# A change to a kernel

A Trainium2 kernel in raw Bass. Each change is traced through the code before it is run; then its result is given, and at the end why.

## The kernel

This version passes the check below. Parts that the changes do not touch are left out, as marked.

~~~python
from contextlib import ExitStack
import concourse.bass as bass
from concourse import mybir
F32 = mybir.dt.float32
BF16 = mybir.dt.bfloat16
F8 = mybir.dt.float8e4
I32 = mybir.dt.int32
ALU = mybir.AluOpType
ACT = mybir.ActivationFunctionType
X = mybir.AxisListType.X
P = 128
D = 32
G = 62
EC = P * G
HB = 98
NP = HB * P
BG = 14
# ... lines 18 to 21 left out
REC = D + 1
WIN = 256
YA = D + 1
# ... lines 25 to 32 left out
WHOLE = (P - 1) // 16 * 16
# ... lines 34 to 36 left out
        self.turn, self.slot = turn, slot
# ... lines 38 to 41 left out
        self.turn, self.place = turn, place
# ... lines 43 to 52 left out
        self.hs = slice(self.h0, self.h0 + self.n)
        self.across = slice(self.h0 * P, (self.h0 + self.n) * P)
    def ahead(self, k):
        past, place = divmod(self.place + k, self.per_turn)
# ... lines 57 to 64 left out
def build_program(nc, x, src, dst, edge_attr, edge_weight, eps, w1, b1, w2, b2, w_lin, w_src, w_tgt,
                  gate_bias, out):
    N = x.shape[0]
    E = src.shape[0]
    L = eps.shape[0]
    NCH = -(-E // EC)
# ... lines 71 to 76 left out
    NT = NP + 2 * P
    QUADS = E // (QUAD * TILE)
    TILES = QUAD * QUADS
    REST = N - (P - 1) * HB
# ... lines 81 to 86 left out
    w_dram = nc.dram_tensor("slot_weight", (NCH, P, HB), F32, kind="Internal").ap()
    x2p_dram = nc.dram_tensor("x2_parts", (NT, 3 * D), BF16, kind="Internal").ap()
# ... lines 89 to 92 left out
    with ExitStack() as ctx:
        def sb(name, shape, dt=F32, scope=ctx):
# ... lines 95 to 97 left out
        banks = ctx.enter_context(nc.psum_tensor("banks", [P, 8, BANK], F32))
        ident = sb("ident", [P, P])
        ident_bf = sb("ident_bf", [P, P], BF16)
        ones = sb("ones", [P, P])
        stack = sb("stack", [P, D])
# ... lines 103 to 106 left out
        eps_col = sb("eps_col", [P, 1])
# ... lines 108 to 110 left out
        xs = sb("xs", [P, HB, D])
        lodl = sb("lodl", [P, NCH, 2 * HB], BF16)
        stat = sb("stat", [P, HB])
# ... lines 114 to 126 left out
        earlier = sb("earlier", [P, G, P], BF16, sort)
# ... lines 128 to 151 left out
        before = sb("before", [P, 2, 31, HB, 2], BF16, sort)
# ... lines 153 to 156 left out
        parts = sb("parts", [P, HB, 3, D], BF16, mid)
        agg = sb("agg", [P, NT], F32, mid)
# ... lines 159 to 170 left out
        agg3 = sb("agg3", [P, NT], F32, late)
        w_all = sb("w_all", [P, NCH, HB], F32, late)
        parts3 = sb("parts3", [P, HB, 3, YA], BF16, late)
# ... lines 174 to 187 left out
        dis = sb("dis", [P, HB], F32, late)
# ... lines 189 to 232 left out
        rooms = (room01, room01, room23, room23)
        grid = banks[:, :, :].rearrange("p c n -> p (c n)")[:, 0:HB * D].rearrange("p (b f) -> p b f", f=D)
# ... lines 235 to 238 left out
        far_p = far(5, WIN, 1)
# ... lines 240 to 245 stand in the diff
            sem("lows_made"), sem("lows_turned"), sem("base_made"), sem("base_spread"))
# ... lines 247 to 265 left out
        added = {q: sem(f"added{q}") for q in (0, 1, 3)}
# ... lines 267 to 276 left out
        weights_in, pass_kept = sem("weights_in"), hot_t_made[3]
        turned = {q: sem(f"turned{q}") for q in (0, 1, 3)}
        params_cleared = {q: sem(f"params_cleared{q}") for q in (1, 2)}
        params_in = {q: sem(f"params_in{q}") for q in (1, 2)}
        tabled = sem("tabled")
        inner_made = {q: sem(f"inner_made{q}") for q in (1, 2)}
        inner_turned = {q: sem(f"inner_turned{q}") for q in (1, 2)}
        inner_copied = {q: sem(f"inner_copied{q}") for q in (1, 2)}
        hidden, rectified = sem("hidden"), sem("rectified")
        projected = {q: sem(f"projected{q}") for q in (1, 2)}
        evacuated = {q: sem(f"evacuated{q}") for q in (1, 2)}
        centred = [sem(f"centred{q}") for q in range(4)]
        rooted = [sem(f"rooted{q}") for q in range(4)]
        ready = [sem(f"ready{q}") for q in range(4)]
        stored = [sem(f"stored{q}") for q in range(4)]
# ... lines 292 to 313 left out
        def chunks(eng, first=0):
# ... lines 315 to 350 left out
        def node_view(table, cols):
            return table[0:NP, cols].rearrange("(l h) f -> l h f", h=HB)
# ... lines 353 to 357 left out
        def _(sp):
# ... lines 359 to 424 left out
            def load_params(layer):
                room = rooms[layer]
                if layer == 1:
                    sp.wait_ge(params_cleared[1], 2)
                    for q in range(4):
                        d = slice(q * D, (q + 1) * D)
                        sp.dma_start(room.w1_row[d, d], w1[last_layer, :, :]).then_inc(params_in[1], 16)
                        sp.dma_start(room.w2_row[d, d], w2[last_layer, :, :]).then_inc(params_in[1], 16)
                        sp.dma_start(room.b1_col[d, :], b1[last_layer, :].rearrange("(n a) -> n a", a=1)
                                     ).then_inc(params_in[1], 16)
                    sp.dma_start(room.b2_all, b2[last_layer:last_layer + 1, :].to_broadcast([P, D])
                                 ).then_inc(params_in[1], 16)
                    sp.dma_start(room.scale, row(eps)[:, last_layer:last_layer + 1].to_broadcast([P, 1])
                                 ).then_inc(params_in[1], 16)
                if layer == 2:
                    sp.wait_ge(params_cleared[2], 1)
                    for q in range(4):
                        d = slice(q * D, (q + 1) * D)
                        sp.dma_start(room.wt[d, 0, d], w_lin).then_inc(params_in[2], 16)
                    sp.dma_start(room.vec_src, row(w_src).to_broadcast([P, D])).then_inc(params_in[2], 16)
# ... lines 445 to 457 stand in the diff
                             .rearrange("c h r -> c (h r)").to_broadcast([P, BG * P])
# ... lines 459 to 462 left out
            def load_far(blk):
                sp.dma_start(dl_bc[:, blk.across],
# ... lines 465 to 476 left out
            def load_chunk(chunk, par):
                base = window_base(sp, chunk + 1)
                with nc.allow_non_contiguous_dma(reason="rows of four"):
                    sp.dma_start(b_win[:, par, :, :], bp_dram[bass.ds(base, WIN), :].rearrange(
                        "(a p) f -> p a f", p=P)).then_inc(chunk_in[1][par], 16)
            def fast():
# ... lines 483 to 494 stand in the diff
                for k in range(BPC):
                    load_dl(nth(k))
                for blk, more in by_pass():
# ... lines 498 to 500 left out
                    if more >= RING:
# ... lines 502 to 508 stand in the diff
                sp.wait_ge(near_out, 16 * BLOCKS)
# ... lines 510 to 537 left out
            def general():
                for layer in range(4):
                    sp.dma_start(z_dram.rearrange("(p a) q -> p a q", p=P),
                                 zeros[:, 0:REC].unsqueeze(1).to_broadcast([P, NT // P, REC])).then_inc(z_zeroed, 16)
                    load_tiles(layer)
                    sp.wait_ge(tiles_done, layer + 1)
                    sp.dma_start(rooms[layer].hs, node_view(z_dram, slice(0, D))).then_inc(z_back, 16)
                    if layer == 2:
                        with nc.allow_non_contiguous_dma(reason="one word per node"):
                            sp.dma_start(deg[:, :].unsqueeze(2), node_view(z_dram, slice(D, D + 1))
# ... lines 548 to 554 stand in the diff
                    if layer == 2:
                        sp.dma_start(node_view(y_dram, slice(0, D)), room23.hs).then_inc(stored[2], 16)
                        with nc.allow_non_contiguous_dma(reason="one word per node"):
                            sp.dma_start(node_view(y_dram, slice(D, D + 1)), room23.a.unsqueeze(2)
                                         ).then_inc(stored[2], 16)
                            sp.dma_start(node_view(y_dram, slice(D + 1, D + 2)), room23.b.unsqueeze(2)
                                         ).then_inc(stored[2], 16)
                        sp.wait_ge(stored[2], 48)
# ... lines 563 to 565 left out
        def _(pool):
            pool.memset(ident[:, :], 0.0).then_inc(made, 1)
# ... lines 568 to 611 left out
            def fast():
# ... lines 613 to 618 left out
            def general():
# ... lines 620 to 623 left out
                for layer in range(4):
                    table = general_tables[layer]
                    cols = table.shape[1]
                    half, past = layer // 2, 16 * QUADS * (layer % 2)
                    if layer:
                        pool.wait_ge(stored[layer - 1], 48 if layer == 3 else 16)
                    pool.wait_ge(z_zeroed, 16 * (layer + 1))
                    with pool.Fori(0, QUADS) as t:
                        wait_alone(pool, ends_in[layer], 32 * t + 32)
                        for j in range(QUAD):
# ... lines 634 to 644 left out
                            pool.indirect_dma_start(
                                out=z_dram, out_offset=bass.IndirectOffsetOnAxis(ap=gen.target, axis=0),
                                in_=gen.totals, in_offset=None, compute_op=ALU.add).then_inc(tile_out[half][j], 16)
                            wait_alone(pool, tile_out[half][j], 16 * t + (past + 16))
# ... lines 649 to 656 stand in the diff
            v.memset(src_n[96:P, NCH - 1, :], 1 << 21)
            dve.drain().then_inc(cleared, 1)
            v.memset(zeros[:, :], 0.0)
            v.memset(xs[:, :, :], 0.0)
            dve.drain().then_inc(cleared, 1)
            v.memset(eps_col[:, :], EPS)
            v.memset(windows[:, :], NP)
# ... lines 664 to 759 left out
            def split(parts_of, rest):
                for q in range(3):
                    v.tensor_copy(parts_of(q), rest)
                    dve.drain()
# ... lines 764 to 793 stand in the diff
                    v.tensor_scalar(dis[:, :], deg[:, :], 1.0, None, ALU.max)
                    dve.drain().then_inc(deg_made, 1)
                    dve.sem_inc(inner_made[2], 1)
                    dve.wait_ge(deg_rooted, 1)
# ... lines 798 to 860 stand in the diff
                ids = lodl[:, bass.ds(blk.chunk, 1), HB + blk.h0:HB + blk.h0 + blk.n].rearrange(
                    "p c (a t) -> p (c a) t", t=2)
                steps = iota_d[:, :, :] if q == 3 else far_d
                v.tensor_tensor(hot[:, blk.slot, 0:half], ids.unsqueeze(2).to_broadcast([P, half, WIN, 2]),
                                steps.unsqueeze(1).to_broadcast([P, half, WIN, 2]), ALU.is_equal
                                ).then_inc(hot_d_made[q], 1)
            def make_hot_t(q, blk):
# ... lines 868 to 872 left out
                v.tensor_tensor(by_two(hot_t[:, blk.slot, 0:blk.n * P]), by_two(lo_bc[:, blk.across]),
                                far_p.to_broadcast([P, blk.n * P // 2, 2]), ALU.is_equal).then_inc(hot_t_made[q], 1)
# ... lines 875 to 987 left out
            def sum_gated():
# ... lines 989 to 1023 left out
                dve.drain().then_inc(added[3], 1)
            def fast():
# ... lines 1026 to 1029 left out
                v.tensor_copy(room01.hs, xs[:, :, :])
                v.memset(agg[:, :], 0.0)
                dve.drain()
# ... lines 1033 to 1045 stand in the diff
                    dve.wait_ge(rows_out[slot], 16 * (TURNS + 1))
                dve.wait_ge(x_in, 32)
# ... lines 1048 to 1050 left out
                for layer in range(4):
                    half, past = layer // 2, 16 * QUADS * (layer % 2)
                    key = 0 if layer == 2 else 1
                    with dve.Fori(0, QUADS) as t:
                        for j in range(QUAD):
# ... lines 1056 to 1085 left out
                            if layer == 3:
# ... lines 1087 to 1090 left out
                                v.tensor_scalar(gen.msg[:, 0:D], gen.got[:, 0:D], gen.logit, None, ALU.mult)
                            dve.drain().then_inc(same_made, 1)
                            dve.wait_ge(tile_sum, number + 1)
                            v.tensor_copy(gen.totals, banks[0:TILE, 1, 0:REC])
# ... lines 1095 to 1101 stand in the diff
            s = nc.scalar
# ... lines 1103 to 1129 left out
            def copy_moved(c):
# ... lines 1131 to 1134 left out
                act.wait_ge(rows_out[c.slot], 16 * c.turn + 16)
                s.copy(rows_now[:, c.slot, :], banks[0:HB, 6, 0:2 * P]).then_inc(rows_copied, 1)
# ... lines 1137 to 1141 left out
            for c, last in chunks(act):
                if not last:
                    copy_prefixes(Chunk(c.turn + c.slot, 1 - c.slot))
# ... lines 1145 to 1153 stand in the diff
                def copy_rows(g):
                    act.wait_ge(inner_turned[layer], g + 1)
# ... lines 1156 to 1179 stand in the diff
                              .rearrange("c h r -> c (h r)").to_broadcast([P, blk.n * P])
# ... lines 1181 to 1259 left out
                    make_gate(blk)
# ... lines 1261 to 1276 stand in the diff
                        with act.Fori(0, TILES) as t:
                            act.wait_ge(gate_in, t + 1)
                            s.activation(gen.logit, gen.logit, ACT.Sigmoid).then_inc(gate_out, 1)
                    nodes(layer)
            fast_or_general(act, fast, general)
        @block.tensor
        def _(pe):
# ... lines 1284 to 1290 left out
            t.transpose(banks[0:NCH, 6, P:2 * P], high[:, :], ident[:, :]).then_inc(lows_turned, 1)
# ... lines 1292 to 1297 left out
            def count_before(c):
                pe.wait_ge(hot_h_made, c.number + 1)
                for g in range(G):
                    mm = t.matmul(banks[:, 0, 0:HB], band[:, P - 1 - g:2 * P - 1 - g], group_of(hot_h[:, c.slot], g),
                                  start=(g == 0), stop=(g == G - 1))
                mm.then_inc(grouped, 1)
                for k in range(FILLS):
# ... lines 1305 to 1307 left out
                    for j in range(4 if k < FILLS - 1 else 2):
                        g = 4 * k + j
                        sums = banks[:, 1 + k % 4, j * HB:(j + 1) * HB]
                        t.matmul(sums, below[:, :], group_of(hot_h[:, c.slot], g), start=True, stop=False)
                        mm = t.matmul(sums, earlier[:, g, :], in_group[:, :], start=False, stop=True)
                    mm.then_inc(prefixed, 1)
            def move(c):
                pe.wait_ge(moved_made, c.number + 1)
                for g in range(G):
                    mm = t.matmul(banks[:, 5, 0:2 * HB].rearrange("p (q h) -> p q h", q=2), group_of(hot_r, g),
                                  moved[:, :, g // 2, :, g % 2], start=(g == 0), stop=(g == G - 1))
                mm.then_inc(moved_done, 1)
                pe.wait_ge(lodl_made, c.number + 1)
                pe.wait_ge(rows_copied, c.number + 1)
                for q in (0, 1):
                    mm = t.matmul(banks[0:HB, 6, q * P:(q + 1) * P],
                                  lodl[:, bass.ds(c.number, 1), q * HB:(q + 1) * HB].rearrange("p c h -> p (c h)"),
                                  ident_bf[:, :], start=True, stop=True)
                mm.then_inc(rows_turned, 1)
            count_before(Chunk(0, 0))
            for c, last in chunks(pe):
                if not last:
                    count_before(Chunk(c.turn + c.slot, 1 - c.slot))
                move(c)
            pe.wait_ge(worst_made, 1)
# ... lines 1333 to 1384 stand in the diff
                         ).then_inc(summed[q], 2)
            def slots_of(blk, g):
                return slice(g * P, (g + 1) * P)
            def kept_of(blk, g):
                return slice((blk.h0 + g) * P, (blk.h0 + g + 1) * P)
            def sum_block(q, blk, rows, hot):
                pe.wait_ge(hot_d_made[q], blk.number + 1)
                if blk.b == 0:
                    pe.wait_ge(added[q], blk.chunk + 1)
                for g in range(blk.n):
                    mm = t.matmul(banks[0:3 * D, 6 + blk.par, 0:WIN], rows[:, g, :],
                                  hot[:, blk.slot, g // 2, :, g % 2], start=(blk.b == 0 and g == 0),
                                  stop=(blk.b == blk.per_chunk - 1 and g == blk.n - 1))
                mm.then_inc(summed[q], 1)
            def sum_sources():
                def gather(blk):
                    pe.wait_ge(hot_t_made[0], blk.number + 1)
                    for g in range(blk.n):
                        mm = t.matmul(banks[:, 2 * blk.slot + g // 5, 3 * D * (g % 5):3 * D * (g % 5 + 1)],
# ... lines 1404 to 1414 left out
            def sum_edges():
                def gather(blk):
                    pe.wait_ge(hot_t_made[1], blk.number + 1)
                    for g in range(BG):
                        for q in range(3):
                            mm = t.matmul(banks[:, blk.slot, D * g:D * g + D], hot_t[:, blk.slot, slots_of(blk, g)],
# ... lines 1421 to 1474 left out
            def sum_gated():
                def gather(blk):
# ... lines 1477 to 1479 left out
                    for g in range(BG):
# ... lines 1481 to 1484 left out
                        for k in (0, 1):
                            mm = t.matmul(banks[:, blk.third, at + YA:at + 36], hot_far[:, blk.b, k, slots_of(blk, g)],
                                          b_win[:, blk.par, k, 0:3], start=(k == 0), stop=(k == 1))
                    mm.then_inc(gathered[3], 1)
# ... lines 1489 to 1497 left out
            def fast():
# ... lines 1499 to 1517 stand in the diff
                        number = i + TILES * layer
                        pe.wait_ge(keys_made, number + 1)
                        t.matmul(banks[0:TILE, 0, 0:TILE], gen.wide, ident[0:TILE, 0:TILE], start=True, stop=True
                                 ).then_inc(keys_turned, 1)
                        pe.wait_ge(same_made, number + 1)
# ... lines 1523 to 1529 stand in the diff
def kernel(**inputs):
# ... lines 1531 to 1538 left out
        args.append(nc.dram_tensor(name, a.shape, mybir.dt.from_np(a.dtype), kind="ExternalInput").ap())
# ... lines 1540 to 1544 left out
~~~

## The check

Each version is built for the chip and then run in the instruction-level simulator with its race detector on. The run must end, and the outputs must be finite and agree with the reference within bounds. A version can fail by a data race, a semaphore race, a deadlock, NaN or inf, wrong values, a read of memory that it has not written, or a refusal by the build. The simulator fills memory that was never written with NaN and refuses most reads of bytes that still belong to an earlier tile.

## Change 1, to the kernel above

~~~diff
--- before.py
+++ after.py
@@ -240,6 +240,27 @@
         far_h, far_r = far(7, 0, HB), far(7, HB, P)
         far_lo, far_dl = far(7, HB + P, G // 2), far(7, HB + P + G // 2, G // 2)
         groups = [range(h, min(h + 4, HB)) for h in range(0, HB, 4)]
+        thirds, quarters = ((0, 32), (32, 64), (64, HB)), ((0, 24), (24, 48), (48, 72), (72, HB))
+        pieces = (thirds, quarters, thirds, thirds)
+        def groups_of(layer, k):
+            first, end = pieces[layer][k]
+            return range(first // 4, (end + 3) // 4)
+        def sums_at(layer, k):
+            first, end = pieces[layer][k]
+            if layer != 1:
+                return grid[:, first:end, :]
+            return banks[:, 2 * (k % 2):2 * (k % 2) + 2, :].rearrange("p c n -> p (c n)")[
+                :, 0:(end - first) * D].rearrange("p (b f) -> p b f", f=D)
+        def inner_at(layer, g):
+            if layer == 1:
+                return banks[:, 4, 0:P]
+            return banks[:, g % 2, 0:P]
+        def hidden_at(g):
+            return banks[:, 5, 0:P]
+        def projected_at(layer, g):
+            if layer == 1:
+                return banks[:, 6 + g % 2, 0:P]
+            return banks[:, 4 + g % 4, 0:P]
         made, numbered, src_in, dst_in, x_in, cleared = (sem("made"), sem("numbered"), sem("src_in"), sem("dst_in"),
                                                          sem("x_in"), sem("cleared"))
         lows_made, lows_turned, base_made, base_spread = (
@@ -445,13 +466,19 @@
                     sp.dma_start(room.vec_tgt, row(w_tgt).to_broadcast([P, D])).then_inc(params_in[2], 16)
                     sp.dma_start(room.bias, row(gate_bias).to_broadcast([P, 1])).then_inc(params_in[2], 16)
             def store_out():
-                sp.wait_ge(ready[3], 1)
-                for first, end in ((0, WHOLE), (WHOLE, P - 1)):
-                    sp.dma_start(out[first * HB:end * HB, :].rearrange("(l h) f -> l h f", h=HB), xs[first:end, :, :]
-                                 ).then_inc(stored[3], 16)
-                sp.dma_start(out[(P - 1) * HB:N, :].rearrange("(l h) f -> l h f", h=REST), xs[P - 1:P, 0:REST, :]
-                             ).then_inc(stored[3], 16)
-                sp.wait_ge(stored[3], 48)
+                stores = 0
+                for k, (a, b) in enumerate(pieces[3]):
+                    sp.wait_ge(ready[3], k + 1)
+                    for first, end in ((0, WHOLE), (WHOLE, P - 1)):
+                        sp.dma_start(out[first * HB:end * HB, :].rearrange("(l h) f -> l h f", h=HB)[:, a:b, :],
+                                     xs[first:end, a:b, :]).then_inc(stored[3], 16)
+                        stores += 16
+                    if a < REST:
+                        end = min(b, REST)
+                        sp.dma_start(out[(P - 1) * HB + a:(P - 1) * HB + end, :].rearrange("(l h) f -> l h f", h=end - a),
+                                     xs[P - 1:P, a:end, :]).then_inc(stored[3], 16)
+                        stores += 16
+                sp.wait_ge(stored[3], stores)
             def load_dl(blk):
                 sp.dma_start(dl_bc[:, room_of(blk)],
                              row_dram[blk.chunk:blk.chunk + 1, 1, blk.h0:blk.h0 + BG, :]
@@ -483,12 +510,14 @@
                 load_params(1)
                 for slot in (0, 1):
                     sp.wait_ge(w_out[slot], 16 * (TURNS + 1))
-                sp.wait_ge(turned[1], 1)
-                sp.dma_start(w_all[:, :, :], w_dram.rearrange("c p h -> p c h")).then_inc(weights_in, 16)
-                sp.wait_ge(ready[1], 1)
-                sp.dma_start(node_view(x2p_dram, slice(0, 3 * D)), parts[:, :, :, :].rearrange("p h q f -> p h (q f)")
-                             ).then_inc(stored[1], 16)
-                sp.wait_ge(stored[1], 16)
+                for k, (first, end) in enumerate(pieces[1]):
+                    if k == 2:
+                        sp.wait_ge(turned[1], len(pieces[1]))
+                        sp.dma_start(w_all[:, :, :], w_dram.rearrange("c p h -> p c h")).then_inc(weights_in, 16)
+                    sp.wait_ge(ready[1], k + 1)
+                    sp.dma_start(node_view(x2p_dram, slice(0, 3 * D))[:, first:end, :],
+                                 parts[:, first:end, :, :].rearrange("p h q f -> p h (q f)")).then_inc(stored[1], 16)
+                sp.wait_ge(stored[1], 16 * len(pieces[1]))
                 first = Block(0, 0)
                 for k in range(RING):
                     load_window(nth(k))
@@ -502,7 +531,7 @@
                         load_window(nth(blk.number + RING))
                     store_far(blk)
                 load_params(2)
-                sp.wait_ge(ready[2], 1)
+                sp.wait_ge(ready[2], len(pieces[2]))
                 with nc.allow_non_contiguous_dma(reason="rows of four"):
                     sp.dma_start(node_view(bp_dram, slice(0, 4)), room23.b_parts).then_inc(stored[2], 16)
                 sp.wait_ge(stored[2], 16)
@@ -548,7 +577,7 @@
                                          ).then_inc(z_back, 16)
                     load_params(layer)
                     if layer < 3:
-                        sp.wait_ge(ready[layer], 1)
+                        sp.wait_ge(ready[layer], len(pieces[layer]))
                     if layer < 2:
                         sp.dma_start(node_view(t_dram, slice(0, D)), xs[:, :, :]).then_inc(stored[layer], 16)
                         sp.wait_ge(stored[layer], 16)
@@ -649,8 +678,8 @@
                         pool.sem_inc(quads_done, 1)
                     pool.sem_inc(tiles_done, 1)
             fast_or_general(pool, fast, general)
-        across = lambda v: v.unsqueeze(2).to_broadcast([P, HB, D])
-        along = lambda v: v.unsqueeze(1).to_broadcast([P, HB, D])
+        across = lambda v: v.unsqueeze(2).to_broadcast([P, v.shape[1], D])
+        along = lambda v, n: v.unsqueeze(1).to_broadcast([P, n, D])
         @block.vector
         def _(dve):
             v = nc.vector
@@ -764,30 +793,93 @@
                     if q < 2:
                         v.tensor_tensor(rest, rest, parts_of(q), ALU.subtract)
                         dve.drain()
-            def nodes(layer, sums, fast):
-                room = rooms[layer]
+            def nodes(layer, fast):
+                room, cuts = rooms[layer], pieces[layer]
+                def sums_of(k):
+                    if not fast:
+                        return room.hs[:, cuts[k][0]:cuts[k][1], :]
+                    dve.wait_ge(turned[layer], k + 1)
+                    return sums_at(layer, k)
+                def centre(k):
+                    a, b = cuts[k]
+                    rows, temp, means = xs[:, a:b, :], room.tmp[:, a:b, :], stat[:, a:b]
+                    dve.drain()
+                    v.tensor_reduce(means, rows, X, ALU.add)
+                    dve.drain()
+                    v.tensor_scalar(means, means, 1.0 / D, None, ALU.mult)
+                    dve.drain()
+                    v.tensor_tensor(rows, rows, across(means), ALU.subtract)
+                    dve.drain()
+                    v.tensor_tensor(temp, rows, rows, ALU.mult)
+                    dve.drain()
+                    v.tensor_reduce(means, temp, X, ALU.add).then_inc(centred[layer], 1)
+                def scale(k):
+                    a, b = cuts[k]
+                    rows, roots = xs[:, a:b, :], stat[:, a:b]
+                    dve.wait_ge(rooted[layer], k + 1)
+                    v.reciprocal(roots, roots)
+                    dve.drain()
+                    v.tensor_tensor(rows, rows, across(roots), ALU.mult)
+                    dve.drain()
+                    if layer < 2 and fast:
+                        v.tensor_copy(room.hs[:, a:b, :], rows)
+                        dve.drain()
+                        split(lambda q: parts[:, a:b, q, :], room.hs[:, a:b, :])
+                    if layer == 2:
+                        temp = room.tmp[:, a:b, :]
+                        if k == 0:
+                            dve.wait_ge(params_in[2], 16 * 7)
+                        v.tensor_tensor(temp, rows, along(room.vec_src, b - a), ALU.mult)
+                        dve.drain()
+                        v.tensor_reduce(room.a[:, a:b], temp, X, ALU.add)
+                        dve.drain()
+                        v.tensor_tensor(temp, rows, along(room.vec_tgt, b - a), ALU.mult)
+                        v.tensor_tensor(room.hs[:, a:b, :], rows, across(dis[:, a:b]), ALU.mult)
+                        dve.drain()
+                        v.tensor_reduce(room.b[:, a:b], temp, X, ALU.add)
+                        if fast:
+                            split(lambda q: parts3[:, a:b, q, 0:D], room.hs[:, a:b, :])
+                        if k == len(cuts) - 1:
+                            dve.drain()
+                            v.tensor_scalar(room.b, room.b, room.bias, None, ALU.add)
+                            dve.drain()
+                            if fast:
+                                v.tensor_copy(room.b_left, room.b)
+                                v.memset(room.b_parts, 0.0)
+                                dve.drain()
+                                split(lambda q: parts3[:, :, q, D], room.a)
+                                split(lambda q: room.b_parts[:, :, q], room.b_left)
+                    dve.drain().then_inc(ready[layer], 1)
+                def add_inner(k):
+                    a, b = cuts[k]
+                    v.scalar_tensor_tensor(out=room.hs[:, a:b, :], in0=xs[:, a:b, :], scalar=room.scale, in1=sums_of(k),
+                                           op0=ALU.mult, op1=ALU.add)
+                    dve.drain().then_inc(inner_made[1], 1)
                 if layer == 1:
                     v.memset(room.w1_row, 0.0).then_inc(params_cleared[1], 1)
                     v.memset(room.w2_row, 0.0).then_inc(params_cleared[1], 1)
                     dve.wait_ge(tabled, 1)
                     v.tensor_copy(room.wt.rearrange("f a g -> f (a g)"), banks[:, 7, 0:2 * P]).then_inc(tabled, 1)
                     v.tensor_scalar(room.scale, room.scale, 1.0, None, ALU.add)
-                    if fast:
-                        dve.wait_ge(turned[1], 1)
                     dve.drain()
-                    v.scalar_tensor_tensor(out=room.hs, in0=xs[:, :, :], scalar=room.scale, in1=sums,
-                                           op0=ALU.mult, op1=ALU.add)
-                    dve.drain().then_inc(inner_made[1], 1)
-                    for g, blocks in enumerate(groups):
-                        dve.wait_ge(projected[1], g + 1)
-                        n = len(blocks)
-                        v.tensor_tensor(room.hs[:, blocks[0]:blocks[0] + n, :],
-                                        room.b2_all.unsqueeze(1).to_broadcast([P, n, D]),
-                                        banks[:, 4 + g % 4, 0:n * D].rearrange("p (b f) -> p b f", f=D), ALU.add
-                                        ).then_inc(evacuated[1], 1)
-                    dve.drain()
-                    v.scalar_tensor_tensor(out=xs[:, :, :], in0=room.hs, scalar=0.0, in1=xs[:, :, :],
-                                           op0=ALU.max, op1=ALU.add)
+                    add_inner(0)
+                    add_inner(1)
+                    for k, (a, b) in enumerate(cuts):
+                        for g in groups_of(1, k):
+                            dve.wait_ge(projected[1], g + 1)
+                            blocks = groups[g]
+                            n = len(blocks)
+                            v.tensor_tensor(room.hs[:, blocks[0]:blocks[0] + n, :],
+                                            room.b2_all.unsqueeze(1).to_broadcast([P, n, D]),
+                                            projected_at(1, g)[:, 0:n * D].rearrange("p (b f) -> p b f", f=D), ALU.add
+                                            ).then_inc(evacuated[1], 1)
+                        dve.drain()
+                        v.scalar_tensor_tensor(out=xs[:, a:b, :], in0=room.hs[:, a:b, :], scalar=0.0,
+                                               in1=xs[:, a:b, :], op0=ALU.max, op1=ALU.add)
+                        centre(k)
+                        scale(k)
+                        if k + 2 < len(cuts):
+                            add_inner(k + 2)
                 if layer == 2:
                     v.memset(room.wt, 0.0).then_inc(params_cleared[2], 1)
                     v.tensor_scalar(stat[:, :], deg[:, :], 1.0, None, ALU.min)
@@ -798,63 +890,31 @@
                     v.reciprocal(dis[:, :], dis[:, :])
                     dve.drain()
                     v.tensor_tensor(dis[:, :], dis[:, :], stat[:, :], ALU.mult)
-                    for g, blocks in enumerate(groups):
-                        dve.wait_ge(projected[2], g + 1)
-                        rows = xs[:, blocks[0]:blocks[-1] + 1, :]
-                        v.tensor_tensor(rows, rows, banks[:, 4 + g % 4, 0:len(blocks) * D].rearrange(
-                            "p (b f) -> p b f", f=D), ALU.add).then_inc(evacuated[2], 1)
-                if layer == 3:
-                    if fast:
-                        dve.wait_ge(turned[3], 1)
-                    v.tensor_tensor(room.hs, across(dis[:, :]), sums, ALU.mult)
                     dve.drain()
-                    v.tensor_tensor(xs[:, :, :], xs[:, :, :], room.hs, ALU.add)
-                if layer == 0:
-                    if fast:
-                        dve.wait_ge(turned[0], 1)
-                    v.tensor_tensor(xs[:, :, :], xs[:, :, :], sums, ALU.add)
-                dve.drain()
-                v.tensor_reduce(stat[:, :], xs[:, :, :], X, ALU.add)
-                dve.drain()
-                v.tensor_scalar(stat[:, :], stat[:, :], 1.0 / D, None, ALU.mult)
-                dve.drain()
-                v.tensor_tensor(xs[:, :, :], xs[:, :, :], across(stat[:, :]), ALU.subtract)
-                dve.drain()
-                v.tensor_tensor(room.tmp, xs[:, :, :], xs[:, :, :], ALU.mult)
-                dve.drain()
-                v.tensor_reduce(stat[:, :], room.tmp, X, ALU.add).then_inc(centred[layer], 1)
-                dve.wait_ge(rooted[layer], 1)
-                v.reciprocal(stat[:, :], stat[:, :])
-                dve.drain()
-                v.tensor_tensor(xs[:, :, :], xs[:, :, :], across(stat[:, :]), ALU.mult)
-                dve.drain()
-                if layer < 2 and fast:
-                    v.tensor_copy(room.hs, xs[:, :, :])
-                    if layer == 0:
-                        v.memset(agg[:, :], 0.0)
-                    dve.drain()
-                    split(lambda q: parts[:, :, q, :], room.hs)
-                if layer == 2:
-                    dve.wait_ge(params_in[2], 16 * 7)
-                    v.tensor_tensor(room.tmp, xs[:, :, :], along(room.vec_src), ALU.mult)
-                    dve.drain()
-                    v.tensor_reduce(room.a, room.tmp, X, ALU.add)
-                    dve.drain()
-                    v.tensor_tensor(room.tmp, xs[:, :, :], along(room.vec_tgt), ALU.mult)
-                    v.tensor_tensor(room.hs, xs[:, :, :], across(dis[:, :]), ALU.mult)
-                    dve.drain()
-                    v.tensor_reduce(room.b, room.tmp, X, ALU.add)
-                    dve.drain()
-                    v.tensor_scalar(room.b, room.b, room.bias, None, ALU.add)
-                    dve.drain()
-                    if fast:
-                        v.tensor_copy(room.b_left, room.b)
-                        v.memset(room.b_parts, 0.0)
-                        dve.drain()
-                        split(lambda q: parts3[:, :, q, 0:D], room.hs)
-                        split(lambda q: parts3[:, :, q, D], room.a)
-                        split(lambda q: room.b_parts[:, :, q], room.b_left)
-                dve.drain().then_inc(ready[layer], 1)
+                    for k in range(len(cuts)):
+                        for g in groups_of(2, k):
+                            dve.wait_ge(projected[2], g + 1)
+                            rows = xs[:, groups[g][0]:groups[g][-1] + 1, :]
+                            v.tensor_tensor(rows, rows, projected_at(2, g)[:, 0:len(groups[g]) * D].rearrange(
+                                "p (b f) -> p b f", f=D), ALU.add).then_inc(evacuated[2], 1)
+                        centre(k)
+                        if k:
+                            scale(k - 1)
+                    scale(len(cuts) - 1)
+                if layer in (0, 3):
+                    for k, (a, b) in enumerate(cuts):
+                        sums = sums_of(k)
+                        if layer == 3:
+                            v.tensor_tensor(room.hs[:, a:b, :], across(dis[:, a:b]), sums, ALU.mult)
+                            dve.drain()
+                            sums = room.hs[:, a:b, :]
+                        v.tensor_tensor(xs[:, a:b, :], xs[:, a:b, :], sums, ALU.add)
+                        centre(k)
+                        if layer == 0 and fast and k == len(cuts) - 1:
+                            v.memset(agg[:, :], 0.0)
+                        if k:
+                            scale(k - 1)
+                    scale(len(cuts) - 1)
             def make_hot_d(q, blk, hot):
                 dve.wait_ge(summed[q], blk.number + 1)
                 half = blk.n // 2
@@ -1033,13 +1093,13 @@
                 split(lambda q: parts[:, :, q, :], room01.hs)
                 dve.drain().then_inc(parts_made, 1)
                 sum_sources()
-                nodes(0, grid, True)
+                nodes(0, True)
                 sum_edges()
-                nodes(1, grid, True)
+                nodes(1, True)
                 sum_targets()
-                nodes(2, rooms[2].hs, True)
+                nodes(2, True)
                 sum_gated()
-                nodes(3, grid, True)
+                nodes(3, True)
             def general():
                 dve.wait_ge(moved_done, NCH + 1)
                 for slot in (0, 1):
@@ -1095,7 +1155,7 @@
                             dve.drain().then_inc(totals_made, 1)
                     back += 32 if layer == 2 else 16
                     dve.wait_ge(z_back, back)
-                    nodes(layer, rooms[layer].hs, False)
+                    nodes(layer, False)
             fast_or_general(dve, fast, general)
         @block.scalar
         def _(act):
@@ -1145,9 +1205,10 @@
                 copy_moved(c)
             for slot in (0, 1):
                 act.wait_ge(rows_out[slot], 16 * (TURNS + 1))
-            def root(layer):
-                act.wait_ge(centred[layer], 1)
-                s.activation(stat[:, :], stat[:, :], ACT.Sqrt, bias=eps_col[:, :], scale=1.0 / D
+            def root(layer, k):
+                a, b = pieces[layer][k]
+                act.wait_ge(centred[layer], k + 1)
+                s.activation(stat[:, a:b], stat[:, a:b], ACT.Sqrt, bias=eps_col[:, :], scale=1.0 / D
                              ).then_inc(rooted[layer], 1)
             def nodes(layer):
                 room = rooms[layer]
@@ -1156,24 +1217,33 @@
                     if layer == 2 and g >= 2:
                         act.wait_ge(projected[2], g - 1)
                     m = len(groups[g]) * D
-                    s.copy(room.inner[0:m, g % 2, :], banks[0:m, g % 2, 0:P]).then_inc(inner_copied[layer], 1)
+                    s.copy(room.inner[0:m, g % 2, :], inner_at(layer, g)[0:m, :]).then_inc(inner_copied[layer], 1)
                 if layer == 2:
                     act.wait_ge(deg_made, 1)
                     s.activation(dis[:, :], dis[:, :], ACT.Sqrt).then_inc(deg_rooted, 1)
-                    for g in range(len(groups)):
-                        copy_rows(g)
+                    for k in range(len(pieces[2])):
+                        for g in groups_of(2, k):
+                            copy_rows(g)
+                        if k:
+                            root(2, k - 1)
+                    root(2, len(pieces[2]) - 1)
                 if layer == 1:
-                    copy_rows(0)
-                    for g in range(len(groups)):
-                        if g + 1 < len(groups):
-                            copy_rows(g + 1)
-                        act.wait_ge(hidden, g + 1)
-                        if g >= 2:
-                            act.wait_ge(projected[1], g - 1)
-                        m = len(groups[g]) * D
-                        s.activation(room.inner2[0:m, g % 2, :], banks[0:m, 2 + g % 2, 0:P], ACT.Relu,
-                                     bias=room.b1_col[0:m, :]).then_inc(rectified, 1)
-                root(layer)
+                    for k in range(len(pieces[1])):
+                        some = groups_of(1, k)
+                        copy_rows(some[0])
+                        for g in some:
+                            if g + 1 in some:
+                                copy_rows(g + 1)
+                            act.wait_ge(hidden, g + 1)
+                            if g >= 2:
+                                act.wait_ge(projected[1], g - 1)
+                            m = len(groups[g]) * D
+                            s.activation(room.inner2[0:m, g % 2, :], hidden_at(g)[0:m, :], ACT.Relu,
+                                         bias=room.b1_col[0:m, :]).then_inc(rectified, 1)
+                        root(1, k)
+                if layer in (0, 3):
+                    for k in range(len(pieces[layer])):
+                        root(layer, k)
             def load_lo(blk):
                 act.dma_start(lo_bc[:, blk.across],
                               row_dram[bass.ds(blk.chunk, 1), 0, blk.hs, :]
@@ -1261,16 +1331,16 @@
             def fast():
                 act.wait_ge(parts_made, 1)
                 sum_sources()
-                root(0)
-                act.wait_ge(ready[0], 1)
+                nodes(0)
+                act.wait_ge(ready[0], len(pieces[0]))
                 sum_edges()
                 nodes(1)
-                act.wait_ge(ready[1], 1)
+                act.wait_ge(ready[1], len(pieces[1]))
                 sum_targets()
                 nodes(2)
-                act.wait_ge(ready[2], 1)
+                act.wait_ge(ready[2], len(pieces[2]))
                 sum_gated()
-                root(3)
+                nodes(3)
             def general():
                 for layer in range(4):
                     if layer == 3:
@@ -1333,52 +1403,70 @@
             t.matmul(banks[0:1, 7, BANK - 1:BANK], worst[:, 0:1], ones[:, 0:1], start=True, stop=False)
             t.matmul(banks[0:1, 7, BANK - 1:BANK], spread[:, 0:1], ones[0:NCH, 0:1], start=False, stop=True
                      ).then_inc(worst_summed, 1)
-            def turn_sums(q, table):
+            def turn_sums(q, table, k):
+                first, end = pieces[q][k]
+                by_block = table[:, 0:NP].rearrange("k (l h) -> k h l", h=HB)
+                place = sums_at(q, k)
+                for h in range(first, end):
+                    mm = t.matmul(place[:, h - first, :], by_block[:, h, :], stack[:, :], start=True, stop=True)
+                mm.then_inc(turned[q], 1)
+            def turn_all(q, table):
                 pe.wait_ge(added[q], NCH + 3)
-                by_block = table[:, 0:NP].rearrange("k (l h) -> k h l", h=HB)
-                for h in range(HB):
-                    mm = t.matmul(grid[:, h, :], by_block[:, h, :], stack[:, :], start=True, stop=True)
-                mm.then_inc(turned[q], 1)
-            def nodes(layer):
+                for k in range(len(pieces[q])):
+                    turn_sums(q, table, k)
+            def nodes(layer, fast):
                 room = rooms[layer]
-                if layer == 1:
-                    pe.wait_ge(params_in[1], 16 * 14)
-                    t.transpose(banks[:, 7, 0:P], room.w1_row, ident[:, :])
-                    t.transpose(banks[:, 7, P:2 * P], room.w2_row, ident[:, :]).then_inc(tabled, 1)
-                    pe.wait_ge(tabled, 2)
-                else:
-                    pe.wait_ge(params_in[2], 16 * 7)
-                pe.wait_ge(inner_made[layer], 1)
                 def turn(g):
                     blocks = groups[g]
-                    t.transpose(banks[0:len(blocks) * D, g % 2, 0:P],
+                    t.transpose(inner_at(layer, g)[0:len(blocks) * D, :],
                                 room.hs[:, blocks[0]:blocks[-1] + 1, :].rearrange("p b f -> p (b f)"),
                                 ident[:, :]).then_inc(inner_turned[layer], 1)
                 def project(g):
                     if layer == 1:
                         pe.wait_ge(rectified, g + 1)
-                    if g >= 4:
-                        pe.wait_ge(evacuated[layer], g - 3)
+                    slots = 2 if layer == 1 else 4
+                    if g >= slots:
+                        pe.wait_ge(evacuated[layer], g - slots + 1)
                     rows = room.inner2 if layer == 1 else room.inner
                     m = len(groups[g]) * D
-                    t.matmul(banks[:, 4 + g % 4, 0:m], rows[0:m, g % 2, :],
+                    t.matmul(projected_at(layer, g)[:, 0:m], rows[0:m, g % 2, :],
                              room.wt[0:m, 1 if layer == 1 else 0, 0:m], start=True, stop=True
                              ).then_inc(projected[layer], 1)
-                turn(0)
-                for g in range(len(groups)):
-                    if g + 1 < len(groups):
-                        turn(g + 1)
-                    pe.wait_ge(inner_copied[layer], g + 1)
-                    if layer == 1:
-                        m = len(groups[g]) * D
-                        t.matmul(banks[0:m, 2 + g % 2, 0:P], room.wt[0:m, 0, 0:m], room.inner[0:m, g % 2, :],
-                                 start=True, stop=True).then_inc(hidden, 1)
-                        if g >= 1:
-                            project(g - 1)
-                    else:
+                if layer == 1:
+                    if fast:
+                        pe.wait_ge(added[1], NCH + 3)
+                        turn_sums(1, agg, 0)
+                    pe.wait_ge(params_in[1], 16 * 14)
+                    t.transpose(banks[:, 7, 0:P], room.w1_row, ident[:, :])
+                    t.transpose(banks[:, 7, P:2 * P], room.w2_row, ident[:, :]).then_inc(tabled, 1)
+                    if fast:
+                        turn_sums(1, agg, 1)
+                    pe.wait_ge(tabled, 2)
+                    for k in range(len(pieces[1])):
+                        some = groups_of(1, k)
+                        pe.wait_ge(inner_made[1], k + 1)
+                        turn(some[0])
+                        for g in some:
+                            pe.wait_ge(inner_copied[1], g + 1)
+                            if g + 1 in some:
+                                turn(g + 1)
+                            if g > some[0]:
+                                project(g - 1)
+                            m = len(groups[g]) * D
+                            t.matmul(hidden_at(g)[0:m, :], room.wt[0:m, 0, 0:m], room.inner[0:m, g % 2, :],
+                                     start=True, stop=True).then_inc(hidden, 1)
+                        project(some[-1])
+                        if fast and k + 2 < len(pieces[1]):
+                            turn_sums(1, agg, k + 2)
+                else:
+                    pe.wait_ge(params_in[2], 16 * 7)
+                    pe.wait_ge(inner_made[2], 1)
+                    turn(0)
+                    for g in range(len(groups)):
+                        if g + 1 < len(groups):
+                            turn(g + 1)
+                        pe.wait_ge(inner_copied[2], g + 1)
                         project(g)
-                if layer == 1:
-                    project(len(groups) - 1)
             null = zeros[:, :].bitcast(BF16)
             def start_sums(q):
                 t.matmul(banks[0:3 * D, 7, 0:WIN], null[0:1, 0:3 * D], null[0:1, 0:WIN], start=True, stop=True
@@ -1499,19 +1587,18 @@
                 pe.wait_ge(parts_made, 1)
                 start_sums(0)
                 sum_sources()
-                turn_sums(0, agg)
-                pe.wait_ge(ready[0], 1)
+                turn_all(0, agg)
+                pe.wait_ge(ready[0], len(pieces[0]))
                 start_sums(1)
                 sum_edges()
-                turn_sums(1, agg)
-                nodes(1)
-                pe.wait_ge(ready[1], 1)
+                nodes(1, True)
+                pe.wait_ge(ready[1], len(pieces[1]))
                 sum_targets()
-                nodes(2)
-                pe.wait_ge(ready[2], 1)
+                nodes(2, True)
+                pe.wait_ge(ready[2], len(pieces[2]))
                 start_sums(3)
                 sum_gated()
-                turn_sums(3, agg3)
+                turn_all(3, agg3)
             def general():
                 for layer in range(4):
                     with pe.Fori(0, TILES) as i:
@@ -1523,7 +1610,7 @@
                         t.matmul(banks[0:TILE, 1, 0:REC], gen.same, gen.msg, start=True, stop=True
                                  ).then_inc(tile_sum, 1)
                     if layer in (1, 2):
-                        nodes(layer)
+                        nodes(layer, False)
             fast_or_general(pe, fast, general)
 _INS = ["x", "src", "dst", "edge_attr_32", "edge_weight", "L1_gnn_eps", "L1_gnn_W1", "L1_gnn_b1",
         "L1_gnn_W2", "L1_gnn_b2", "L2_gnn_weight", "L3_gnn_w_src", "L3_gnn_w_tgt", "L3_gnn_gate_bias"]
~~~

### Trace

1. Hunks in order.
- 240: adds `pieces` (thirds 0/32/64/98, quarters 0/24/48/72/98), `groups_of`, `sums_at`. Layer 1 banks become: sums in 0-1 or 2-3, inner 4, hidden 5, projected 6-7.
- 445: `store_out` per piece; `ready[3]`, `stored[3]`.
- 483: x2p store per quarter; `w_all` load moved to k == 2; `turned[1]`, `ready[1]`, `stored[1]`.
- 502, 548: `ready` waits become `len(pieces)`.
- 649: `across`, `along` take a size.
- 764, 798: DVE `nodes` split into `centre`, `scale`, `add_inner`; `stat`, `xs`, `room.*`, `agg` memset.
- 1033, 1095: call sites.
- 1145, 1156, 1261: ACT `root(layer, k)`, per-piece loops.
- 1333, 1499, 1523: PE `turn_sums` per piece, `turn_all`, reordered layer 1 loop.

2. Indices. There are 25 groups. Thirds give groups 0-7, 8-15, 16-24; quarters give 0-5, 6-11, 12-17, 18-24. Every cut is a multiple of 4, so each group lies in one piece. The last quarter has 26·32 = 832 columns, within 1024; each 32-column matmul output stays inside one bank. Thirds in `grid`: 32·32 = 1024 columns, so piece 0 is banks 0-1, piece 1 banks 2-3, piece 2 columns 2048-3135, banks 4-6.

3. Layers 0 and 3, PSUM. Does DVE read a bank PE still writes? The Trainium skill, "PSUM — Partial Sum Buffer", states that two engines on one bank and quadrant collide even at different addresses. DVE reads piece k after `wait_ge(turned[layer], k + 1)`, and PE's later pieces use other banks by step 2. The memset of `agg` sits at k = 2, after `turned[0] >= 3`, which the last matmul reading `agg` raises; "TensorE: Matmul & The Clock Gate" states that matmuls complete in program order. No overlap remains.

4. `stat` between DVE and ACT. `root(layer, k)` touches `stat[:, a:b]` after `centred >= k+1`, while DVE's `centre(k+1)` works on disjoint SBUF columns. `scale(k)` waits `rooted >= k+1`. Counts: 3, 4, 3, 3 increments of `centred`, `rooted` and `ready`, equal to the new waits. In layer 2 `stat` is first read by the `dis` multiply; a `dve.drain()` follows before `centre(0)`.

5. Layer 1 sums banks. `turn_sums(1, agg, 0)` writes banks 0-1 after `added[1] >= NCH + 3`, the old wait. k = 1 writes banks 2-3. `turn_sums(k+2)` rewrites the banks of piece k at the end of piece k, after `pe.wait_ge(inner_made[1], k + 1)`; `add_inner(k)` raises that on a drain after its read. PE's groups use banks 4-7 only. Reuse is ordered.

6. Bank 4, single inner slot. `turn(g+1)` follows `inner_copied[1] >= g+1`, raised by the copy out of bank 4. `turn(some[0])` at g = 6 follows `inner_copied >= 6` taken in trip g = 5. `copy_rows(g)` waits `inner_turned >= g+1`.

7. Bank 5, single hidden slot. Hidden matmul g for g > some[0] follows `project(g-1)`, which waits `rectified >= g`: the Relu that read bank 5 is complete. At g = 6, `project(5)` closed piece 0 with `rectified >= 6`. Same at 12 and 18.

8. `room.inner`, slot g % 2, layer 1. `copy_rows(g+1)` overwrites the slot that hidden matmul g-1 read. ACT order: copy 0, copy 1, wait `hidden >= 1`, Relu 0, copy 2. Before copy g+1, ACT has passed `hidden >= g` in trip g-1, so matmul g-1 is complete. At g = 6 the copy follows `hidden >= 6`; copy 7 replaces slot 1, read by hidden 5, also covered. `inner2` keeps `projected[1] >= g - 1`.

9. Banks 6-7. `project(g)` waits `evacuated >= g - 1` for g >= 2, the read of group g-2 in the same bank. `project(1)` writes bank 7 after `tabled >= 2`, the copy of the weights. `project(0)` writes bank 6; the reader of the edge sums in banks 6-7 is left out, and `added[1]` precedes it on PE.

10. Deadlock in layer 1? DVE: `add_inner(0)` needs turned 1; `add_inner(1)` needs turned 2, which PE issues before `tabled >= 2` with no wait. Piece 0: PE turn 0, ACT copy 0, PE turn 1, hidden 0, ACT copy 1, Relu 0, PE project 0, and so on to project 5, whose `evacuated >= 4` DVE supplies. PE then turns sums 2 and starts piece 1 (`inner_made >= 2`), blocking at `inner_copied >= 7`. ACT runs `root(1,0)` first; it needs `centred >= 1`, which needs only `projected >= 6`. `project(6)` needs `evacuated >= 5`, met. DVE's `add_inner(2)` needs turned 3, already issued. At k = 2 PE waits `inner_made >= 3`, given before DVE's piece 1 evacuations. No cycle forms.

11. `room.hs` in layer 1. `add_inner(k+2)` writes columns of piece k+2, which PE reads only after `inner_made >= k+3`. The evacuation of group g overwrites rows that `turn(g)` read; the chain turned, copied, hidden, rectified, projected orders it. DVE neighbours: the Relu-add has a drain before it, and `centre` opens with one.

12. Layer 2 progress. ACT copies 0-15, then `root(2,0)`; `centred >= 1` needs `projected >= 8`, available. DVE then evacuates 8-15; `project(15)` needs `inner_copied >= 16` and `evacuated >= 12`, both met. `root(2,1)` follows copy 24, which needs `projected >= 23`, hence `evacuated >= 19`; DVE must pass `scale(0)`, needing `rooted >= 1`, already given. It completes.

13. Layer 2 `room.hs`: `scale(0)` writes rows 0-31 while PE may transpose later groups of other rows; PE's reads of rows 0-31 are ordered through `projected >= 8`. The removed drain after the `room.b` reduce: `split` touches `hs` and `parts3`, and drains after its first copy; `centre` and the final block open with drains. In the general path the next instruction after the `room.b` reduce is a drain. Whether `room.tmp` aliases another buffer is left out.

14. SP. The `w_all` load waits `turned[1] >= 4`, all reads of `agg` by PE, as before. Turned 4 comes at the end of piece 1 and does not depend on SP. The DVE now writes `parts` pieces 0-1 before that load; whether the `late` tensors overlay `parts` is left out, and the same overlap in time existed before, since the load did not wait on `ready[1]`. `parts` pieces are written after `turned[layer] >= 1`, so after `added`, behind the gathers. `stored[1]`: 4·16 = 64, waited in full. `stored[3]`: `stores` counts the DMAs issued, waited in full. The value of N is not printed; the `a < REST` guard with `min(b, REST)` keeps the tail rows in bounds. Stores of piece k read `xs[:, a:b]` after `ready[3] >= k+1`, and DVE later writes other rows only.

15. Operands. Each DVE instruction has at most one PSUM input; pointer scalars are unchanged; no SBUF or semaphore is added. General path: `turned` is skipped, `inner_made[1]` reaches 4 as PE expects, and `ready[3]` reaches 3.

16. Weighing. No printed line yields a fault. The riskiest new access is the hidden matmul into the single bank 5 against the Relu reading it, closed by `pe.wait_ge(rectified, g + 1)` in `project(g - 1)` placed ahead of it. Residual risk lies in left-out buffer overlays. The forecast is a pass.

Verdict before the run: it passes the check (chance of passing: 77 in 100).

### Result

The version passed the check. It also gave the right result on a Trainium2 chip.

## Why change 1 passed

A near version failed with a data race:

~~~text
PsumBankConflict: PSUM bank conflict (core 0): Activation READ(banks) and the earlier PE WRITE(banks) both use PSUM bank 4, partitions 0-31, and nothing orders them: the earlier instruction is PE instruction #43733 and engine Activation is only synchronized with PE instructions through #43732.
Prior Instruction I-64381 :  PE Matmult out=[dt.float32@banks_set+2176:[[4096, 128], [1, 128]]] in=[dt.float32@ident_set:[[128, 128], [1, 128]], dt.float32@lo_bc_set+128:[[6272, 128], [1, 128]]] start_tensor_calc=True stop_tensor_calc=True is_transpose=True tile_size=(128, 128) tile_position=(0, 0)  update:S[inner_turned1]++1
[cut]
~~~

From that version to this one:

~~~diff
--- before.py
+++ after.py
@@ -254,11 +254,11 @@
         def inner_at(layer, g):
             if layer == 1:
-                return banks[:, 4, g % 2 * P:g % 2 * P + P]
+                return banks[:, 4, 0:P]
             return banks[:, g % 2, 0:P]
         def hidden_at(g):
-            return banks[:, 5, g % 2 * P:g % 2 * P + P]
+            return banks[:, 5, 0:P]
         def projected_at(layer, g):
             if layer == 1:
-                return banks[:, 6 + g % 2, g % 4 // 2 * P:g % 4 // 2 * P + P]
+                return banks[:, 6 + g % 2, 0:P]
             return banks[:, 4 + g % 4, 0:P]
         made, numbered, src_in, dst_in, x_in, cleared = (sem("made"), sem("numbered"), sem("src_in"), sem("dst_in"),
@@ -1425,6 +1425,7 @@
                     if layer == 1:
                         pe.wait_ge(rectified, g + 1)
-                    if g >= 4:
-                        pe.wait_ge(evacuated[layer], g - 3)
+                    slots = 2 if layer == 1 else 4
+                    if g >= slots:
+                        pe.wait_ge(evacuated[layer], g - slots + 1)
                     rows = room.inner2 if layer == 1 else room.inner
                     m = len(groups[g]) * D
@@ -1447,12 +1448,12 @@
                         turn(some[0])
                         for g in some:
+                            pe.wait_ge(inner_copied[1], g + 1)
                             if g + 1 in some:
                                 turn(g + 1)
-                            pe.wait_ge(inner_copied[1], g + 1)
+                            if g > some[0]:
+                                project(g - 1)
                             m = len(groups[g]) * D
                             t.matmul(hidden_at(g)[0:m, :], room.wt[0:m, 0, 0:m], room.inner[0:m, g % 2, :],
                                      start=True, stop=True).then_inc(hidden, 1)
-                            if g > some[0]:
-                                project(g - 1)
                         project(some[-1])
                         if fast and k + 2 < len(pieces[1]):
~~~

The tightest place is layer 1's PSUM staging, now with half as many banks per role: inner in bank 4, hidden in bank 5, projected in banks 6-7. The deciding rule comes from the Trainium skill, "PSUM — Partial Sum Buffer": two engines on one bank and quadrant collide even at different addresses. The message agrees.

The near version double-buffered inside bank 4, `banks[:, 4, g % 2 * P:g % 2 * P + P]`, and issued `turn(g + 1)` before waiting on `inner_copied[1]`. Its message names a transpose, I-64381, raising `inner_turned1`, at offset 2176 = 4·512 + 128: the odd half of bank 4. The Activation read is likely `copy_rows` of the preceding even group, which waits only for that group's own transpose. The columns differ, the bank is the same, and nothing orders the pair. The original kernel had the same issue order but alternated banks, `banks[0:m, g % 2, 0:P]`.

Here `pe.wait_ge(inner_copied[1], g + 1)` precedes `turn(g + 1)`, so the copy out of bank 4 is complete first. Bank 5 is held likewise: `project(g - 1)`, with its `rectified` wait, precedes the hidden matmul. Banks 6-7 wait `evacuated` at `g - slots + 1` with two slots. That the near version would also conflict in banks 5-7 is not run.

The trace in hindsight. Step 6 decided it: `inner_copied[1] >= g+1` ahead of `turn(g+1)` is the order the near version lacked. Steps 7 and 9 closed banks 5 and 6-7; step 16 ranked bank 5 riskiest, while the message names bank 4.

Step 10 is false in "with no wait": `pe.wait_ge(params_in[1], 16 * 14)` stands before `turn_sums(1, agg, 1)`. SP's `load_params(1)` supplies it once DVE has raised `params_cleared[1]`, which it does before `add_inner(0)`, so no cycle follows. For the same reason "does not depend on SP" in step 14 holds only for SP's later instructions. Step 10's "needs only `projected >= 6`" leaves out `turned[1] >= 2` and `tabled >= 1`, but PE raises both before `project(5)`, so it holds.

Steps 9, 13 and 14 rested on left-out lines: the reader of the edge sums, `room.tmp` aliasing, `late` overlays. Step 14 also leaned on "the same overlap in time existed before". The check raised nothing at these places.

To carry over. When a change repacks PSUM staging into fewer banks, map each slot to its bank and check that the wait for the reader's completion comes before the next PE write into that bank. Different columns of one bank and quadrant do not make a second buffer.
